# A change to a kernel

A Trainium2 kernel in raw Bass. Each change is traced through the code before it is run; then its result is given, and at the end why.

## The inputs

The reference program's inputs, by name, type and shape:

~~~text
x: float32 [8, 128, 128]
ctx_1024: float32 [8, 120, 128]
mask_BxSxS2_bf0: bool [8, 128, 120]
L0_attn_ln_g: float32 [128]
L0_attn_ln_b: float32 [128]
L0_attn_w_qkvb: float32 [128, 512]
L0_attn_b_qkvb: float32 [512]
L0_attn_w_out: float32 [128, 128]
L0_attn_b_out: float32 [128]
L0_xattn_Wq: float32 [128, 1024]
L0_xattn_Wk: float32 [128, 1024]
L0_xattn_Wv: float32 [128, 1024]
L0_xattn_Wr: float32 [128, 1024]
L0_xattn_ub_w: float32 [64]
L0_xattn_vb_w: float32 [64]
L0_xattn_head_w: float32 [128, 16]
L0_xattn_Wo: float32 [1024, 128]
L0_xattn_ln_g: float32 [128]
L0_xattn_ln_b: float32 [128]
L0_ffn_Wg: float32 [128, 8]
L0_ffn_W1: float32 [8, 128, 176]
L0_ffn_W2: float32 [8, 128, 176]
L0_ffn_W3: float32 [8, 176, 128]
L0_ffn_Ws1: float32 [128, 352]
L0_ffn_Ws2: float32 [128, 352]
L0_ffn_Ws3: float32 [352, 128]
~~~

## The kernel

This version passes the check below. Parts that the changes do not touch are left out, as marked.

~~~python
import concourse.bass as bass
from concourse import mybir
from contextlib import ExitStack
B, T, C = 8, 128, 128
NH, DH = 16, 8
CH = 32
NC = T // CH
J = 120
XH, DK = 16, 64
PAIRS = XH // 2
# ... lines 11 to 17 stand in the diff
HCH = EXP + EXP // 2 + 3
BANK = 512
# ... lines 20 to 30 stand in the diff
    ctx = ExitStack()
    with ctx:
        def sb(name, shape, dt=fp32):
            return ctx.enter_context(nc.sbuf_tensor(name, shape, dt))
        def sem(name):
            return ctx.enter_context(nc.semaphore(name))
        hk = sb("hk", [128, PAIRS, B, J])
        hv = sb("hv", [J, B, XH * DK])
        xs = sb("xs", [128, B, C])
        qn = sb("qn", [128, B, C])
        qT = sb("qT", [128, B * T])
# ... lines 42 to 56 stand in the diff
        mv = sb("mv", [128, B, 2])
        rs = sb("rs", [128, B])
        var = sb("var", [128, B])
# ... lines 60 to 67 stand in the diff
        region = sb("region", [128, REGION])
        at = [0]
        def cut(*shape, p=128):
            n = 1
            for s in shape:
                n *= s
            assert at[0] + n <= REGION, at[0] + n
            a = region[0:p, at[0]:at[0] + n]
            at[0] += n
            names = "abcd"[:len(shape)]
            if len(shape) == 1:
                return a
            return a.rearrange(f"p ({' '.join(names)}) -> p {' '.join(names)}",
                               **dict(zip(names, shape)))
# ... lines 82 to 96 left out
        ctxT_s = cut(B, J)
        sq = z.rearrange("p b t -> p (b t)")
        attT = sq
# ... lines 100 to 113 stand in the diff
        hid = cut(HCH, GT)
        gact = cut(4, GT)
        y3 = cut(B, C)
# ... lines 117 to 119 left out
        ps = ctx.enter_context(nc.psum_tensor("ps", [128, 8, BANK], fp32))
        ld = {n: sem("ld_" + n) for n in
# ... lines 122 to 155 left out
        mask_ready = sem("mask_ready")
        relb_ps = sem("relb_ps")
        relb_ready = sem("relb_ready")
        x2_ps = sem("x2_ps")
        qn_ready = sem("qn_ready")
        qnT_ps = sem("qnT_ps")
        qT_ready = sem("qT_ready")
# ... lines 163 to 171 stand in the diff
        pT_ps = sem("pT_ps")
        pT_ready = sem("pT_ready")
# ... lines 174 to 181 stand in the diff
        z3_ready = sem("z3_ready")
        z3T_ps = sem("z3T_ps")
        z3T_ready = sem("z3T_ready")
        route_ps = sem("route_ps")
        logits_ready = sem("logits_ready")
        route_sub = sem("route_sub")
        route_exp = sem("route_exp")
        up_ps = sem("up_ps")
        act_ready = sem("act_ready")
        hid_ready = sem("hid_ready")
        down_ps = sem("down_ps")
        down_used = sem("down_used")
        stored = sem("stored")
        vec = sem("vec")
        pool_own = sem("pool_own")
# ... lines 197 to 217 stand in the diff
            for h in range(2):
                sp.dma_start(xs[:, h * GB:(h + 1) * GB, :],
                             x[h * GB:(h + 1) * GB, :, :].rearrange("b t c -> t b c")).then_inc(ld[f"x{h}"], 16)
            sp.dma_start(ident[:, :], consts[:, 0:128]).then_inc(ld["ident"], 16)
            sp.dma_start(wqkvb_s, w_qkvb).then_inc(ld["wqkvb"], 16)
            sp.dma_start(same_head[:, :], consts[:, 128:256]).then_inc(ld["same"], 16)
            sp.dma_start(sel.rearrange("p a b -> p (a b)"), consts[:, 256:256 + DH * 128]).then_inc(ld["sel"], 16)
            sp.dma_start(rows_s[:, :, :].rearrange("p a c -> p (a c)"),
                         rows.rearrange("a c -> (a c)").partition_broadcast(128)).then_inc(ld["rows"], 16)
            sp.dma_start(WrT_s[:, :, :], WrT).then_inc(ld["Wr"], 16)
            sp.dma_start(ctxT_s, ctxT).then_inc(ld["ctx"], 16)
# ... lines 229 to 241 stand in the diff
            for b in range(B):
                sp.wait_ge(down_used, 3 * (b + 1))
                sp.dma_start(out[b, :, :], y3[:, b, :]).then_inc(stored, 16)
            sp.wait_ge(stored, 16 * B)
        @block.gpsimd
        def _(pool):
            nc.gpsimd.memset(neg_half[:, :], -0.5).then_inc(pool_own, 1)
            pool.wait_ge(pool_own, 1)
            def inverse_roots(i, g):
                pool.wait_ge(var_ready, i + 1)
                nc.gpsimd.tensor_tensor(rs[:, g * GB:(g + 1) * GB], var[:, g * GB:(g + 1) * GB],
                                        neg_half[:, 0:GB], ALU.pow).then_inc(rs_ready, 1)
# ... lines 254 to 263 left out
            nc.gpsimd.tensor_tensor(kkv[:, :, 0:T - 1], kv[:, :, 0:T - 1], kv[:, :, 1:T],
                                    ALU.mult).then_inc(kk_ready, 1)
            pool.wait_ge(ld["rows"], 16)
            nc.gpsimd.tensor_tensor(xs[:, :, :], xs[:, :, :],
                                    rows_s[:, 0:1, :].to_broadcast([128, B, C]), ALU.add).then_inc(base_ready, 1)
            pool.wait_ge(ld["mask"], 16)
# ... lines 270 to 278 stand in the diff
            act.wait_ge(ld["cols"], 16)
            for h in range(2):
                act.wait_ge(zT_ps, h + 1)
                nc.scalar.activation(nT[:, h * GT:(h + 1) * GT], ps[:, h, :], ACT.Identity,
                                     scale=cols_s[:, 0:1], bias=cols_s[:, 1:2]).then_inc(nT_ready, 1)
            for h in range(2):
                act.wait_ge(k_ps, h + 1)
                nc.scalar.activation(sq[:, h * GT:(h + 1) * GT], ps[:, 2 + h, :], ACT.Square,
                                     bias=cols_s[:, 3:4]).then_inc(sq_ready, 1)
                nc.scalar.activation(kT[:, h * GT:(h + 1) * GT], ps[:, 2 + h, :], ACT.Identity,
                                     bias=cols_s[:, 3:4]).then_inc(kT_ready, 1)
# ... lines 290 to 332 left out
            for h in range(2):
                act.wait_ge(beta_ps, h + 1)
                nc.scalar.activation(beta[:, h * GT:(h + 1) * GT], ps[:, 6 + h, :], ACT.Tanh,
                                     bias=small[:, 0:1], scale=0.5).then_inc(beta_ready, 1)
            spread_out(kx, 0, 1)
            for h in range(2):
                act.wait_ge(v_ps, h + 1)
                nc.scalar.activation(vT[:, h * GT:(h + 1) * GT], ps[:, h, :], ACT.Identity,
                                     bias=cols_s[:, 4:5]).then_inc(v_ready, 1)
# ... lines 342 to 345 left out
            for h in range(2):
                act.wait_ge(q_ps, h + 1)
                nc.scalar.activation(qT[:, h * GT:(h + 1) * GT], ps[:, 6 + h, :], ACT.Identity,
                                     bias=cols_s[:, 2:3]).then_inc(q_ready, 1)
# ... lines 350 to 352 left out
            for r in range(2):
                nc.scalar.activation(relb[:, r:XH:2], ps[:, 6 + r, r:XH:2], ACT.Copy).then_inc(relb_ready, 1)
# ... lines 355 to 361 left out
            att_out(1)
            chunk_out(3)
            att_out(2)
# ... lines 365 to 441 stand in the diff
            norms = [0]
            def own(ins):
                ins.then_inc(vec, 1)
                count[0] += 1
            def settle():
                dve.wait_ge(vec, count[0])
# ... lines 448 to 526 left out
            for t in range(T):
# ... lines 528 to 543 left out
                if s == CH - 1:
                    dve.wait_ge(scan_step, done + (3 if t < T - 1 else 2))
                    dve.wait_ge(spread_ev, 4 * c + 4)
                    nc.vector.tensor_tensor(qx[:, c % 2, :, :, :], hist[:, :, :, 0:DH], qx[:, c % 2, :, :, :],
                                            ALU.mult).then_inc(scan_done, 1)
            dve.wait_ge(base_ready, 1)
            for g in range(NG):
                b0, b1 = g * GB, (g + 1) * GB
                dve.wait_ge(x2_ps, g + 1)
                own(nc.vector.tensor_tensor(xs[:, b0:b1, :], xs[:, b0:b1, :],
                                            ps[:, g, :].rearrange("p (b c) -> p b c", b=GB), ALU.add))
                settle()
                stats(xs, b0, b1)
                aggregate(b0, b1)
# ... lines 558 to 580 stand in the diff
                elif stage == 2:
                    variance(b0, b1)
                elif stage == 3:
                    normalise(qn, qn, b0, b1, 7 + 2 * g)
                elif stage == 4:
                    settle()
                    own(nc.vector.tensor_tensor(qn[:, b0:b1, :], qn[:, b0:b1, :],
                                                rows_s[:, 1:2, :].to_broadcast([128, GB, C]), ALU.mult))
                elif stage == 5:
                    settle()
                    own(nc.vector.tensor_tensor(qn[:, b0:b1, :], qn[:, b0:b1, :],
                                                rows_s[:, 2:3, :].to_broadcast([128, GB, C]), ALU.add))
                elif stage == 6:
                    settle()
                    own(nc.vector.tensor_tensor(xs[:, b0:b1, :], xs[:, b0:b1, :], qn[:, b0:b1, :], ALU.add))
                elif stage == 7:
                    settle()
                    stats(xs, b0, b1)
                elif stage == 8:
                    aggregate(b0, b1)
                elif stage == 9:
                    variance(b0, b1)
                else:
                    normalise(qn, xs, b0, b1, 8 + 2 * g, z3_ready)
# ... lines 605 to 611 stand in the diff
                top1 = rt[:, 3, :, 0:1].to_broadcast([128, GB, EXP])
                top2 = rt[:, 3, :, 1:2].to_broadcast([128, GB, EXP])
                settle()
                if stage == 0:
                    dve.wait_ge(logits_ready, g + 1)
                    for b in range(GB):
                        own(nc.vector.max(rt[:, 3, b, :], rt[:, 0, b, :]))
                elif stage == 1:
                    nc.vector.tensor_tensor(rt[:, 1, :, :], logit, top1, ALU.subtract).then_inc(route_sub, 1)
# ... lines 621 to 639 left out
                elif stage == 9:
                    dve.wait_ge(route_exp, g + 1)
# ... lines 642 to 649 left out
            ROUTE = 13
            def hidden(g, i):
                u = g * HCH + i
# ... lines 653 to 659 stand in the diff
                    u = b * 3 + m
                    bank = 4 + u % 3
                    dve.wait_ge(down_ps, u + 1)
                    if m == 0:
                        nc.vector.tensor_tensor(y3[:, b, :], ps[:, bank, 0:C], xs[:, b, :],
                                                ALU.add).then_inc(down_used, 1)
# ... lines 666 to 668 left out
                    for e in range(4):
# ... lines 670 to 673 left out
                        ins = nc.vector.scalar_tensor_tensor(
                            y3[:, b, :], ps[:, bank, e * C:(e + 1) * C], pw[:, b, ex:ex + 1],
                            y3[:, b, :], ALU.mult, ALU.add)
                        if e == 3:
# ... lines 678 to 728 stand in the diff
                    if stage < POST:
                        post(1, stage)
            logits(1)
# ... lines 732 to 740 left out
        def _(pe):
# ... lines 742 to 837 left out
            for b in range(B):
                ins = nc.tensor.transpose(ps[:, b // GB, (b % GB) * C:(b % GB + 1) * C],
                                          attT[:, b * T:(b + 1) * T], ident[:, :])
                if b % GB == GB - 1:
                    ins.then_inc(x2_ps, 1)
# ... lines 843 to 927 stand in the diff
                for bl in range(GB):
                    b = g * GB + bl
                    tok = slice(bl * T, (bl + 1) * T)
                    for m in range(3):
                        u = b * 3 + m
                        bank = 4 + u % 3
# ... lines 934 to 950 left out
                        ins.then_inc(down_ps, 1)
            queries(0)
# ... lines 953 to 1023 stand in the diff
            down(0)
            for i in range(HCH):
                up(1, i)
            down(1)
def _layout(i):
    import numpy as np
    a = {k: np.asarray(v) for k, v in i.items()}
    def heads(w):
        return np.ascontiguousarray(w.reshape(C, DK, XH).transpose(0, 2, 1).reshape(C, XH * DK))
# ... lines 1033 to 1042 stand in the diff
    sel = np.stack([same * (p[:, None] % DH == j) for j in range(DH)], 1).astype(np.float32)
    consts = np.concatenate([ident, same, sel.reshape(128, DH * 128)], 1)
    def up(w, ws):
        o = np.zeros((C, HCH, 128), np.float32)
        o[:, :EXP] = w[:, :, :128].transpose(1, 0, 2)
        for e in range(EXP):
            r = 64 * (e % 2)
            o[:, EXP + e // 2, r:r + REST] = w[e, :, 128:]
        o[:, 12] = ws[:, 0:128]
        o[:, 13] = ws[:, 128:256]
        o[:, 14, :SHID - 256] = ws[:, 256:]
        return o
# ... lines 1055 to 1064 left out
    cols = np.stack([a["L0_attn_ln_g"], a["L0_attn_ln_b"], bq[0], bq[1], bq[2], bq[3],
                     twice(a["L0_xattn_ub_w"]), twice(a["L0_xattn_vb_w"])], 1)
    rows = np.stack([a["L0_attn_b_out"], a["L0_xattn_ln_g"], a["L0_xattn_ln_b"]])
# ... lines 1068 to 1079 stand in the diff
def kernel(**inputs):
    import numpy as np
    import concourse.bacc as bacc
# ... lines 1083 to 1095 left out
~~~

## The check

Each version is built for the chip and then run in the instruction-level simulator with its race detector on. The run must end, and the outputs must be finite and agree with the reference within bounds. A version can fail by a data race, a semaphore race, a deadlock, NaN or inf, wrong values, a read of memory that it has not written, or a refusal by the build. The simulator fills memory that was never written with NaN and refuses most reads of bytes that still belong to an earlier tile.

## Change 1, to the kernel above

~~~diff
--- before.py
+++ after.py
@@ -11,7 +11,6 @@
 GB = 4
 NG = B // GB
 GT = GB * T
-NREL = T + J - 1
 EXP, HID = 8, 176
 REST = HID - 128
 SHID = 352
@@ -20,11 +19,12 @@
 LN_EPS = 1e-5
 NORM_EPS = 1e-6
 SCALE = float(C) ** -0.5
-NEG = -1.0e9
-def layer(nc, x, ctxT, maskT, w_qkvb, w_out, cols, rows, consts, Wq, Wk, Wv, WrT, Wo, head_w, rel_tab,
+NEG = -2.0 ** 60
+def layer(nc, x, ctxT, mask, w_qkvb, w_out, cols, rows, consts, Wq, Wk, Wv, WrT, Wo, head_w, rot_tab,
           Wg, W1, W2, W3, out):
     fp32 = mybir.dt.float32
     u8 = mybir.dt.uint8
+    bf16 = mybir.dt.bfloat16
     ALU = mybir.AluOpType
     ACT = mybir.ActivationFunctionType
     AX = mybir.AxisListType.X
@@ -42,15 +42,16 @@
         Wq_s = sb("Wq_s", [128, XH * DK])
         WrT_s = sb("WrT_s", [128, PAIRS, C])
         Wo_s = sb("Wo_s", [128, PAIRS, C])
-        rel_s = sb("rel_s", [128, NREL])
+        turn_s = sb("turn_s", [128, 2 * T + J])
         ident = sb("ident", [128, 128])
         same_head = sb("same_head", [128, 128])
         hw_s = sb("hw_s", [128, XH])
         Wg_s = sb("Wg_s", [128, EXP])
         rows_s = sb("rows_s", [128, 3, C])
         cols_s = sb("cols_s", [128, 8])
-        maskadd = sb("maskadd", [J, B, T])
-        mask_s = sb("mask_s", [J, B, T], u8)
+        maskadd = sb("maskadd", [128, B, J], bf16)
+        mask_s = sb("mask_s", [128, B, J], u8)
+        ident_b = sb("ident_b", [128, 128], bf16)
         small = sb("small", [128, 16])
         relb = sb("relb", [128, XH])
         st = sb("st", [128, B, 6])
@@ -60,8 +61,8 @@
         neg_half = sb("neg_half", [128, B])
         nmax = sb("nmax", [128, XH * B])
         rsum = sb("rsum", [128, XH * B])
-        gate = sb("gate", [128, GB, XH])
-        rden = sb("rden", [128, XH])
+        gate = sb("gate", [128, B, XH])
+        rden = sb("rden", [128, 2, GB])
         rt = sb("rt", [128, 12, GB, EXP])
         pw = sb("pw", [128, B, EXP])
         REGION = 26624
@@ -100,14 +101,12 @@
         kk = xn.rearrange("p b t -> p (b t)")
         gT = kk
         at[0] = 0
-        wrel = cut(T, GB * XH)
-        relT = cut(GB * XH, T, p=J)
-        hqu = cut(PAIRS, GT)
-        pbuf = cut(4, 4, J)
-        pT = cut(4, 4, T, p=J)
-        osc = cut(XH * DK)
-        oT = cut(PAIRS, T)
-        at[0] = 0
+        hqu = cut(4, GT)
+        wsw = cut(2, GT)
+        wrot = cut(4, GT)
+        pbuf = cut(4, GB, J)
+        pT = cut(4, GB, T, p=J)
+        oT = cut(2, GB, T)
         W1_s = cut(HCH, 128)
         W2_s = cut(HCH, 128)
         W3_s = cut(HCH, C)
@@ -163,9 +162,10 @@
         hq_ps = sem("hq_ps")
         hq_ev = sem("hq_ev")
         w_ps = sem("w_ps")
-        w_ev = sem("w_ev")
-        rel_ps = sem("rel_ps")
-        rel_ev = sem("rel_ev")
+        w_swapped = sem("w_swapped")
+        w_sines = sem("w_sines")
+        w_cosines = sem("w_cosines")
+        w_ready = sem("w_ready")
         s_ps = sem("s_ps")
         max_ready = sem("max_ready")
         p_ready = sem("p_ready")
@@ -174,8 +174,8 @@
         o_ps = sem("o_ps")
         gate_ps = sem("gate_ps")
         gate_t = sem("gate_t")
-        osc_ready = sem("osc_ready")
-        oT_ps = sem("oT_ps")
+        identb_ready = sem("identb_ready")
+        p_scaled = sem("p_scaled")
         oT_ready = sem("oT_ready")
         y_ps = sem("y_ps")
         y_ready = sem("y_ready")
@@ -197,21 +197,22 @@
         CTX_UNITS = [("k", g, p) for g in range(NG) for p in range(PAIRS)] + \
                     [("v", b, h) for b in range(B) for h in range(2)]
         CTX_SPLIT = 16
-        NU = GB * 4
-        TURN, VALUES = 2, 3
-        STEPS = NU + 7
-        SCALE_AT, OT_AT, Y_AT, SUM_AT = (5, 7), (7, 8), 9, 10
-        def due(i, at):
-            return (i - at) // 4 if i >= at and (i - at) % 4 == 0 and (i - at) // 4 < GB else None
-        def hq_bank(g, p):
-            return 4 + p % 4 if g == 0 else p % 3
-        def head(q4, h):
-            return 8 * (q4 // 2) + 2 * h + q4 % 2
+        NU = NG * XH
+        NP = NU // 2
+        SCORES, SCALED, TURN, VALUES, LAST = 3, 4, 5, 6, 7
+        STEPS = NU + LAST
+        HALF = XH - 1 + LAST
+        POST_AT = {HALF + 1: (0, 1), HALF + 2: (2,), HALF + 3: (3, 4), HALF + 4: (5, 6), HALF + 5: (7, 8),
+                   HALF + 6: (9,), HALF + 7: (10,)}
+        Z3_AT = HALF + 8
+        ROUTE_AT = Z3_AT + 1
+        UP_FROM = max(NU, Z3_AT + 1)
+        UP_EARLY = STEPS - UP_FROM
+        S_BANK, W_BANK, HQ_BANK, PT_BANK, O_BANK, Y_BANK, MISC = 0, 2, 3, 4, 5, 6, 7
+        def up_bank(u):
+            return 2 if u < 3 or u % 2 == 0 else 0
         def expert(m, e):
             return 2 * e + m - 1
-        HQ_EARLY = 4
-        UP_FROM = NU + 2
-        UP_EARLY = STEPS - UP_FROM
         block = ctx.enter_context(nc.Block())
         @block.sync
         def _(sp):
@@ -229,13 +230,13 @@
             sp.dma_start(Wk_s, Wk).then_inc(ld["Wk"], 16)
             sp.dma_start(Wv_s, Wv).then_inc(ld["Wv"], 16)
             sp.dma_start(wout_s, w_out).then_inc(ld["wout"], 16)
-            sp.dma_start(mask_s[:, :, :], maskT).then_inc(ld["mask"], 16)
+            sp.dma_start(mask_s[:, :, :], mask).then_inc(ld["mask"], 16)
             sp.dma_start(Wq_s[:, :], Wq).then_inc(ld["Wq"], 16)
-            sp.dma_start(rel_s[:, :], rel_tab).then_inc(ld["tail"], 16)
+            sp.dma_start(turn_s[:, :], rot_tab).then_inc(ld["tail"], 16)
             sp.dma_start(hw_s[:, :], head_w).then_inc(ld["tail"], 16)
             sp.dma_start(Wg_s[:, :], Wg).then_inc(ld["tail"], 16)
             sp.dma_start(Wo_s[:, :, :], Wo).then_inc(ld["Wo"], 16)
-            sp.wait_ge(rel_ps, NG * T // 8)
+            sp.wait_ge(x2_ps, NG)
             sp.dma_start(W1_s, W1).then_inc(ld["moe"], 16)
             sp.dma_start(W2_s, W2).then_inc(ld["moe"], 16)
             sp.dma_start(W3_s, W3).then_inc(ld["moe"], 16)
@@ -270,9 +271,16 @@
             nc.gpsimd.tensor_scalar(maskadd[:, :, :], mask_s[:, :, :], NEG, None, ALU.mult).then_inc(mask_ready, 1)
             for i in range(4, 6):
                 inverse_roots(i, i % 2)
-            for g in range(NG):
-                inverse_roots(6 + 2 * g, g)
-                inverse_roots(7 + 2 * g, g)
+            for k in range(NU):
+                pool.wait_ge(w_sines, k + 1)
+                pool.wait_ge(w_cosines, k + 1)
+                nc.gpsimd.tensor_tensor(wrot[:, k % 4, :], wrot[:, k % 4, :], wsw[:, k % 2, :],
+                                        ALU.add).then_inc(w_ready, 1)
+                for stage in POST_AT.get(k, ()):
+                    if stage in (2, 9):
+                        inverse_roots(6 + stage // 9, 0)
+            for i in range(8, 10):
+                inverse_roots(i, 1)
         @block.scalar
         def _(act):
             act.dma_start(cols_s[:, :], cols).then_inc(ld["cols"], 16)
@@ -365,77 +373,80 @@
             att_out(3)
             def queries_out(g):
                 act.wait_ge(qnT_ps, g + 1)
-                nc.scalar.activation(qT[:, g * GT:(g + 1) * GT], ps[:, 2 + g, :], ACT.Copy).then_inc(qT_ready, 1)
-            def hq_out(g, p):
-                act.wait_ge(hq_ps, g * PAIRS + p + 1)
-                nc.scalar.activation(hqu[:, p, :], ps[:, hq_bank(g, p), :], ACT.Identity,
+                nc.scalar.activation(qT[:, g * GT:(g + 1) * GT], ps[:, MISC if g else W_BANK, :],
+                                     ACT.Copy).then_inc(qT_ready, 1)
+            def hq_out(pair):
+                act.wait_ge(hq_ps, pair + 1)
+                if pair >= 4:
+                    act.wait_ge(s_ps, 2 * (pair - 4) + 2)
+                nc.scalar.activation(hqu[:, pair % 4, :], ps[:, HQ_BANK, :], ACT.Identity,
                                      scale=SCALE, bias=small[:, 1:2]).then_inc(hq_ev, 1)
+            def swap(k):
+                n = k % XH
+                act.wait_ge(w_ps, k + 1)
+                if k >= 2:
+                    act.wait_ge(w_ready, k - 1)
+                for r in (0, 64):
+                    ins = nc.scalar.activation(wsw[r:r + 64, k % 2, :], ps[64 - r:128 - r, W_BANK, :],
+                                               ACT.Identity, bias=relb[64 - r:128 - r, n:n + 1])
+                ins.then_inc(w_swapped, 1)
+            def exponentials(k):
+                act.wait_ge(max_ready, k + 1)
+                if k >= 4:
+                    act.wait_ge(pT_ps, k - 3)
+                for b in range(GB):
+                    c = GB * k + b
+                    ins = nc.scalar.activation(pbuf[:, k % 4, b, :], ps[:, S_BANK + k % 2, b * J:(b + 1) * J],
+                                               ACT.Exp, bias=nmax[:, c:c + 1], accum_out=rsum[:, c:c + 1])
+                ins.then_inc(p_ready, 1)
+            def outputs_out(pair):
+                act.wait_ge(o_ps, 2 * pair + 2)
+                if pair >= 2:
+                    act.wait_ge(y_ps, pair - 1)
+                nc.scalar.activation(oT[:, pair % 2, :, :], ps[:, O_BANK, :].rearrange("p (b i) -> p b i", b=GB),
+                                     ACT.Copy).then_inc(oT_ready, 1)
             def z3_out(g):
                 act.wait_ge(z3T_ps, g + 1)
-                nc.scalar.activation(qT[:, g * GT:(g + 1) * GT], ps[:, 4, :], ACT.Copy).then_inc(z3T_ready, 1)
+                nc.scalar.activation(qT[:, g * GT:(g + 1) * GT], ps[:, MISC, :], ACT.Copy).then_inc(z3T_ready, 1)
             def gate_act(g, i):
                 u = g * HCH + i
                 act.wait_ge(up_ps, u + 1)
                 if u >= 4:
                     act.wait_ge(hid_ready, u - 3)
-                nc.scalar.activation(gact[:, u % 4, :], ps[:, (u % 2) * 2, :], ACT.Silu).then_inc(act_ready, 1)
+                nc.scalar.activation(gact[:, u % 4, :], ps[:, up_bank(u), :], ACT.Silu).then_inc(act_ready, 1)
+            def route_exponentials(g):
+                act.wait_ge(route_sub, g + 1)
+                nc.scalar.activation(rt[:, 2, :, :], rt[:, 1, :, :], ACT.Exp).then_inc(route_exp, 1)
+            nc.scalar.activation(ident_b[:, :], ident[:, :], ACT.Copy).then_inc(identb_ready, 1)
             queries_out(0)
-            for p in range(PAIRS):
-                hq_out(0, p)
+            hq_out(0)
             queries_out(1)
-            for g in range(NG):
-                if g:
-                    for p in range(2 * HQ_EARLY, PAIRS):
-                        hq_out(g, p)
-                act.wait_ge(relb_ready, 2)
-                for n in range(XH):
-                    act.wait_ge(w_ps, g * XH + n + 1)
-                    nc.scalar.activation(
-                        wrel.rearrange("p i (b n) -> p b i n", n=XH)[:, :, :, n],
-                        ps[:, n % 4, :].rearrange("p (b i) -> p b i", b=GB),
-                        ACT.Identity, bias=relb[:, n:n + 1]).then_inc(w_ev, 1)
-                if g:
+            for s in range(STEPS):
+                if SCORES <= s < NU + SCORES:
+                    exponentials(s - SCORES)
+                if s < NU:
+                    swap(s)
+                if s == 1:
+                    act.wait_ge(gate_ps, 1)
+                    nc.scalar.activation(gate[:, :, :], ps[:, MISC, 0:B * XH].rearrange("p (b n) -> p b n", b=B),
+                                         ACT.Tanh, scale=0.5).then_inc(gate_t, 1)
+                if s % 2 == 1 and (s + 1) // 2 < NP:
+                    hq_out((s + 1) // 2)
+                if s >= VALUES and (s - VALUES) % 2 == 1 and s - VALUES < NU:
+                    outputs_out((s - VALUES) // 2)
+                if s == Z3_AT:
                     z3_out(0)
-                act.wait_ge(gate_ps, g + 1)
-                nc.scalar.activation(gate[:, :, :],
-                                     ps[:, 7, 128:128 + GB * XH].rearrange("p (b n) -> p b n", b=GB),
-                                     ACT.Tanh, scale=0.5).then_inc(gate_t, 1)
-                for i in range(STEPS):
-                    k = g * NU + i
-                    if i < NU:
-                        b, q4 = k // 4, k % 4
-                        act.wait_ge(max_ready, k + 1)
-                        if k >= 4:
-                            act.wait_ge(pT_ps, k - 3)
-                        for h in range(4):
-                            n = b * XH + head(q4, h)
-                            ins = nc.scalar.activation(pbuf[:, k % 4, h, :], ps[:, i % 3, h * J:(h + 1) * J],
-                                                       ACT.Exp, bias=nmax[:, 4 * k + h:4 * k + h + 1],
-                                                       accum_out=rsum[:, n:n + 1])
-                        ins.then_inc(p_ready, 1)
-                    if g == 1 and i == 9:
-                        act.wait_ge(route_sub, 1)
-                        nc.scalar.activation(rt[:, 2, :, :], rt[:, 1, :, :], ACT.Exp).then_inc(route_exp, 1)
-                    for h in range(2):
-                        if (bl := due(i, OT_AT[h])) is not None:
-                            b = g * GB + bl
-                            act.wait_ge(oT_ps, 2 * b + h + 1)
-                            nc.scalar.activation(oT[:, 4 * h:4 * h + 4, :],
-                                                 ps[:, 7, :].rearrange("p (a i) -> p a i", a=4),
-                                                 ACT.Copy).then_inc(oT_ready, 1)
-                    if g == 0 and NU <= i < NU + HQ_EARLY:
-                        hq_out(1, 2 * (i - NU))
-                        hq_out(1, 2 * (i - NU) + 1)
-                    if g == 1 and i >= UP_FROM:
-                        gate_act(0, i - UP_FROM)
+                if s == ROUTE_AT + 2:
+                    route_exponentials(0)
+                if s >= UP_FROM:
+                    gate_act(0, s - UP_FROM)
             for i in range(UP_EARLY, HCH):
                 gate_act(0, i)
             z3_out(1)
             for i in range(HCH):
                 gate_act(1, i)
                 if i == 3:
-                    act.wait_ge(route_sub, 2)
-                    nc.scalar.activation(rt[:, 2, :, :], rt[:, 1, :, :], ACT.Exp).then_inc(route_exp, 1)
+                    route_exponentials(1)
         @block.vector
         def _(dve):
             count = [0]
@@ -558,23 +569,47 @@
                 variance(b0, b1)
             for g in range(NG):
                 normalise(qn, xs, g * GB, (g + 1) * GB, 5 + g, qn_ready)
-            def scale_half(b, h):
-                bl, hs = b % GB, slice(8 * h, 8 * h + 8)
-                own(nc.vector.reciprocal(rden[:, hs], rsum[:, b * XH + 8 * h:b * XH + 8 * h + 8]))
+            def maximum(k):
+                dve.wait_ge(s_ps, k + 1)
+                nc.vector.tensor_reduce(nmax[:, GB * k:GB * k + GB],
+                                        ps[:, S_BANK + k % 2, 0:GB * J].rearrange("p (b j) -> p b j", b=GB),
+                                        AX, ALU.max, negate=True).then_inc(max_ready, 1)
+            def denominators(k):
+                dve.wait_ge(p_ready, k + 1)
+                own(nc.vector.reciprocal(rden[:, k % 2, :], rsum[:, GB * k:GB * k + GB]))
+            def gate_over_denominator(k):
+                g, n = k // XH, k % XH
                 settle()
-                own(nc.vector.tensor_tensor(gate[:, bl, hs], gate[:, bl, hs], rden[:, hs], ALU.mult))
+                own(nc.vector.tensor_tensor(rden[:, k % 2, :], rden[:, k % 2, :],
+                                            gate[:, g * GB:(g + 1) * GB, n], ALU.mult))
+            def scale_rows(k):
                 settle()
-                dve.wait_ge(o_ps, 4 * b + 2 * h + 2)
-                if b >= 1:
-                    dve.wait_ge(oT_ps, 2 * (b - 1) + h + 1)
-                nc.vector.tensor_tensor(
-                    osc[:, h * BANK:(h + 1) * BANK].rearrange("p (n d) -> p n d", d=DK),
-                    ps[:, 5 + h, :].rearrange("p (n d) -> p n d", d=DK),
-                    gate[:, bl, hs].unsqueeze(2).to_broadcast([128, 8, DK]), ALU.mult).then_inc(osc_ready, 1)
+                nc.vector.tensor_tensor(pbuf[:, k % 4, :, :], pbuf[:, k % 4, :, :],
+                                        rden[:, k % 2, :].unsqueeze(2).to_broadcast([128, GB, J]),
+                                        ALU.mult).then_inc(p_scaled, 1)
+            def table(i):
+                return turn_s[:, i * T:(i + 1) * T].unsqueeze(1).to_broadcast([128, GB, T])
+            def sines(k):
+                n = k % XH
+                dve.wait_ge(w_swapped, k + 1)
+                if k >= 4:
+                    dve.wait_ge(s_ps, k - 3)
+                nc.vector.scalar_tensor_tensor(wrot[:, k % 4, :].rearrange("p (b i) -> p b i", b=GB),
+                                               ps[:, W_BANK, :].rearrange("p (b i) -> p b i", b=GB),
+                                               relb[:, n:n + 1], table(0), ALU.add, ALU.mult).then_inc(w_sines, 1)
+            def cosines(k):
+                v = wsw[:, k % 2, :].rearrange("p (b i) -> p b i", b=GB)
+                nc.vector.tensor_tensor(v, v, table(1), ALU.mult).then_inc(w_cosines, 1)
+            def turned_out(k):
+                dve.wait_ge(pT_ps, k + 1)
+                if k >= 4:
+                    dve.wait_ge(o_ps, k - 3)
+                nc.vector.tensor_copy(pT[:, k % 4, :, :], ps[0:J, PT_BANK, :].rearrange("p (b i) -> p b i", b=GB)
+                                      ).then_inc(pT_ready, 1)
             def post(g, stage):
                 b0, b1 = g * GB, (g + 1) * GB
                 if stage == 0:
-                    dve.wait_ge(y_ready, b1)
+                    dve.wait_ge(y_ready, g + 1)
                     stats(qn, b0, b1)
                 elif stage == 1:
                     aggregate(b0, b1)
@@ -605,7 +640,7 @@
             POST = 11
             def logits(g):
                 dve.wait_ge(route_ps, g + 1)
-                nc.vector.tensor_copy(rt[:, 0, :, :], ps[:, 4, 0:GB * EXP].rearrange("p (b e) -> p b e", b=GB)
+                nc.vector.tensor_copy(rt[:, 0, :, :], ps[:, MISC, 0:GB * EXP].rearrange("p (b e) -> p b e", b=GB)
                                       ).then_inc(logits_ready, 1)
             def route(g, stage):
                 logit = rt[:, 0, :, :]
@@ -653,7 +688,7 @@
                 dve.wait_ge(act_ready, u + 1)
                 if i == 0 and g:
                     dve.wait_ge(down_ps, g * GB * 3)
-                nc.vector.tensor_tensor(hid[:, i, :], gact[:, u % 4, :], ps[:, (u % 2) * 2 + 1, :],
+                nc.vector.tensor_tensor(hid[:, i, :], gact[:, u % 4, :], ps[:, up_bank(u) + 1, :],
                                         ALU.mult).then_inc(hid_ready, 1)
             def experts_sum(b):
                 for m in range(3):
@@ -678,51 +713,48 @@
                             ins.then_inc(down_used, 1)
                         else:
                             own(ins)
-            for g in range(NG):
-                if g:
-                    for stage in range(POST):
-                        post(0, stage)
-                dve.wait_ge(mask_ready, 1)
-                for i8 in range(T // 8):
-                    u = g * (T // 8) + i8
-                    dve.wait_ge(rel_ps, u + 1)
-                    nc.vector.tensor_tensor(
-                        relT[:, :, 8 * i8:8 * i8 + 8].rearrange("p (b n) i -> p i b n", b=GB),
-                        ps[0:J, i8 % 4, :].rearrange("p (i b n) -> p i b n", i=8, b=GB),
-                        maskadd[:, g * GB:(g + 1) * GB, 8 * i8:8 * i8 + 8]
-                        .rearrange("p b i -> p i b").unsqueeze(3).to_broadcast([J, 8, GB, XH]),
-                        ALU.add).then_inc(rel_ev, 1)
-                if g:
+            def attended(g):
+                b0, b1 = g * GB, (g + 1) * GB
+                dve.wait_ge(y_ps, (g + 1) * PAIRS)
+                nc.vector.tensor_tensor(qn[:, b0:b1, :], qn[:, b0:b1, :],
+                                        ps[:, Y_BANK, :].rearrange("p (b c) -> p b c", b=GB),
+                                        ALU.add).then_inc(y_ready, 1)
+            dve.wait_ge(ld["tail"], 48)
+            dve.wait_ge(relb_ready, 2)
+            for s in range(STEPS):
+                if SCORES <= s < NU + SCORES:
+                    maximum(s - SCORES)
+                k = s - SCALED
+                scaling = 0 <= k < NU
+                if s == SCALED:
+                    dve.wait_ge(gate_t, 1)
+                    own(nc.vector.tensor_scalar(gate[:, :, :], gate[:, :, :], 0.5, 0.5, ALU.mult, ALU.add))
+                if scaling:
+                    denominators(k)
+                if s < NU:
+                    sines(s)
+                if scaling:
+                    gate_over_denominator(k)
+                if s < NU:
+                    cosines(s)
+                if scaling:
+                    scale_rows(k)
+                if TURN <= s < NU + TURN:
+                    turned_out(s - TURN)
+                if s == HALF:
+                    attended(0)
+                for stage in POST_AT.get(s, ()):
+                    post(0, stage)
+                if s == ROUTE_AT:
                     logits(0)
-                dve.wait_ge(gate_t, g + 1)
-                own(nc.vector.tensor_scalar(gate[:, :, :], gate[:, :, :], 0.5, 0.5, ALU.mult, ALU.add))
-                settle()
-                for i in range(STEPS):
-                    k = g * NU + i
-                    if i < NU:
-                        dve.wait_ge(s_ps, k + 1)
-                        nc.vector.tensor_reduce(nmax[:, 4 * k:4 * k + 4],
-                                                ps[:, i % 3, 0:4 * J].rearrange("p (h j) -> p h j", h=4),
-                                                AX, ALU.max, negate=True).then_inc(max_ready, 1)
-                    if TURN <= i < NU + TURN:
-                        kt = k - TURN
-                        dve.wait_ge(pT_ps, kt + 1)
-                        if kt >= 4:
-                            dve.wait_ge(o_ps, kt - 3)
-                        nc.vector.tensor_copy(pT[:, kt % 4, :, :],
-                                              ps[0:J, 3 + kt % 2, :].rearrange("p (h i) -> p h i", h=4)
-                                              ).then_inc(pT_ready, 1)
-                    for h in range(2):
-                        if (bl := due(i, SCALE_AT[h])) is not None:
-                            scale_half(g * GB + bl, h)
-                    if (bl := due(i, SUM_AT)) is not None:
-                        b = g * GB + bl
-                        dve.wait_ge(y_ps, b + 1)
-                        nc.vector.tensor_tensor(qn[:, b, :], qn[:, b, :], ps[:, 7, 0:C], ALU.add).then_inc(y_ready, 1)
-                    if g and 2 <= i < 2 + ROUTE:
-                        route(0, i - 2)
-                    if g and i >= UP_FROM:
-                        hidden(0, i - UP_FROM)
+                for stage in (2 * (s - ROUTE_AT - 1), 2 * (s - ROUTE_AT - 1) + 1):
+                    if 0 <= stage < ROUTE:
+                        route(0, stage)
+                if s >= UP_FROM:
+                    hidden(0, s - UP_FROM)
+            for stage in range(2 * (STEPS - ROUTE_AT - 1), ROUTE):
+                route(0, stage)
+            attended(1)
             for i in range(UP_EARLY, HCH):
                 hidden(0, i)
                 for stage in (2 * (i - UP_EARLY), 2 * (i - UP_EARLY) + 1):
@@ -843,85 +875,94 @@
             def queries(g):
                 for bl in range(GB):
                     pe.wait_ge(qn_ready, g * GB + bl + 1)
-                    ins = nc.tensor.transpose(ps[:, 2 + g, bl * T:(bl + 1) * T], qn[:, g * GB + bl, :], ident[:, :])
+                    ins = nc.tensor.transpose(ps[:, MISC if g else W_BANK, bl * T:(bl + 1) * T],
+                                              qn[:, g * GB + bl, :], ident[:, :])
                 ins.then_inc(qnT_ps, 1)
-            def hq_project(g, p):
-                back = 4 if g == 0 else 3
-                if p >= back:
-                    pe.wait_ge(hq_ev, g * PAIRS + p - back + 1)
-                nc.tensor.matmul(ps[:, hq_bank(g, p), :], Wq_s[:, p * 128:(p + 1) * 128],
+            def hq_project(pair):
+                g, p = pair // PAIRS, pair % PAIRS
+                if pair:
+                    pe.wait_ge(hq_ev, pair)
+                nc.tensor.matmul(ps[:, HQ_BANK, :], Wq_s[:, p * 128:(p + 1) * 128],
                                  qT[:, g * GT:(g + 1) * GT], start=True, stop=True).then_inc(hq_ps, 1)
-            def scores(g, i):
-                k = g * NU + i
-                b, q4 = k // 4, k % 4
-                bl = b % GB
-                if i >= 3:
-                    pe.wait_ge(p_ready, k - 2)
-                for h in range(4):
-                    n = head(q4, h)
-                    r = 64 * (n % 2)
-                    nc.tensor.matmul(ps[:, i % 3, h * J:(h + 1) * J], relT[:, bl * XH + n, :],
-                                     ident[0:J, 0:J], is_transpose=True, start=True, stop=False)
-                    ins = nc.tensor.matmul(ps[:, i % 3, h * J:(h + 1) * J],
-                                           hqu[r:r + 64, n // 2, bl * T:(bl + 1) * T],
-                                           hk[r:r + 64, n // 2, b, :], start=False, stop=True)
+            def relative(k):
+                n, r = k % XH, 64 * (k % 2)
+                pe.wait_ge(hq_ev, k // 2 + 1)
+                if k:
+                    pe.wait_ge(w_swapped, k)
+                    pe.wait_ge(w_sines, k)
+                nc.tensor.matmul(ps[:, W_BANK, :], WrT_s[r:r + 64, n // 2, :], hqu[r:r + 64, (k // 2) % 4, :],
+                                 start=True, stop=True).then_inc(w_ps, 1)
+            def scores(k):
+                g, n, r = k // XH, k % XH, 64 * (k % 2)
+                bank = S_BANK + k % 2
+                pe.wait_ge(w_ready, k + 1)
+                if k >= 2:
+                    pe.wait_ge(p_ready, k - 1)
+                nc.tensor.matmul(ps[:, bank, 0:GB * J], ident_b[:, :], maskadd[:, g * GB:(g + 1) * GB, :],
+                                 start=True, stop=False)
+                for bl in range(GB):
+                    tok = slice(bl * T, (bl + 1) * T)
+                    nc.tensor.matmul(ps[:, bank, bl * J:(bl + 1) * J], wrot[:, k % 4, tok], turn_s[:, 2 * T:],
+                                     start=False, stop=False)
+                    ins = nc.tensor.matmul(ps[:, bank, bl * J:(bl + 1) * J], hqu[r:r + 64, (k // 2) % 4, tok],
+                                           hk[r:r + 64, n // 2, g * GB + bl, :],
+                                           start=False, stop=(bl == GB - 1))
                 ins.then_inc(s_ps, 1)
             def turn(k):
-                pe.wait_ge(p_ready, k + 1)
-                if k >= 2:
-                    pe.wait_ge(pT_ready, k - 1)
-                for h in range(4):
-                    ins = nc.tensor.transpose(ps[0:J, 3 + k % 2, h * T:(h + 1) * T], pbuf[:, k % 4, h, :],
+                pe.wait_ge(p_scaled, k + 1)
+                if k:
+                    pe.wait_ge(pT_ready, k)
+                for bl in range(GB):
+                    ins = nc.tensor.transpose(ps[0:J, PT_BANK, bl * T:(bl + 1) * T], pbuf[:, k % 4, bl, :],
                                               ident[:, :])
                 ins.then_inc(pT_ps, 1)
             def values(k):
-                b, q4 = k // 4, k % 4
+                g, n, r = k // XH, k % XH, 64 * (k % 2)
                 pe.wait_ge(pT_ready, k + 1)
-                if b >= 1 and q4 % 2 == 0:
-                    pe.wait_ge(osc_ready, 2 * (b - 1) + q4 // 2 + 1)
-                for h in range(4):
-                    n = head(q4, h)
-                    ins = nc.tensor.matmul(ps[:, 5 + n // 8, (n % 8) * DK:(n % 8 + 1) * DK],
-                                           pT[:, k % 4, h, :], hv[:, b, n * DK:(n + 1) * DK],
+                if k % 2 == 0 and k:
+                    pe.wait_ge(oT_ready, k // 2)
+                for bl in range(GB):
+                    ins = nc.tensor.matmul(ps[r:r + 64, O_BANK, bl * T:(bl + 1) * T],
+                                           hv[:, g * GB + bl, n * DK:(n + 1) * DK], pT[:, k % 4, bl, :],
                                            start=True, stop=True)
                 ins.then_inc(o_ps, 1)
-            def turn_outputs(b, h):
-                pe.wait_ge(osc_ready, 2 * b + h + 1)
-                if h:
-                    pe.wait_ge(oT_ready, 2 * b + h)
-                elif b:
-                    pe.wait_ge(y_ready, b)
-                if b % GB == 0:
-                    pe.wait_ge(gate_t, b // GB + 1)
-                for p in range(4):
-                    ins = nc.tensor.transpose(ps[:, 7, p * T:(p + 1) * T],
-                                              osc[:, (4 * h + p) * 128:(4 * h + p + 1) * 128], ident[:, :])
-                ins.then_inc(oT_ps, 1)
-            def last_product(b):
-                pe.wait_ge(oT_ready, 2 * b + 2)
-                for p in range(PAIRS):
-                    ins = nc.tensor.matmul(ps[:, 7, 0:C], oT[:, p, :], Wo_s[:, p, :],
-                                           start=(p == 0), stop=(p == PAIRS - 1))
+            def last_product(pair):
+                g, p = pair // PAIRS, pair % PAIRS
+                pe.wait_ge(oT_ready, pair + 1)
+                if g and p == 0:
+                    pe.wait_ge(y_ready, g)
+                for bl in range(GB):
+                    ins = nc.tensor.matmul(ps[:, Y_BANK, bl * C:(bl + 1) * C], oT[:, pair % 2, bl, :],
+                                           Wo_s[:, p, :], start=(p == 0 and bl == 0),
+                                           stop=(p == PAIRS - 1 and bl == GB - 1))
                 ins.then_inc(y_ps, 1)
+            def gates():
+                for b in range(B):
+                    ins = nc.tensor.matmul(ps[:, MISC, b * XH:(b + 1) * XH], qT[:, b * T:(b + 1) * T], hw_s[:, :],
+                                           start=True, stop=True)
+                ins.then_inc(gate_ps, 1)
             def turn_z3(g):
                 for bl in range(GB):
                     pe.wait_ge(z3_ready, g * GB + bl + 1)
-                    ins = nc.tensor.transpose(ps[:, 4, bl * T:(bl + 1) * T], qn[:, g * GB + bl, :], ident[:, :])
+                    ins = nc.tensor.transpose(ps[:, MISC, bl * T:(bl + 1) * T], qn[:, g * GB + bl, :], ident[:, :])
                 ins.then_inc(z3T_ps, 1)
             def route(g):
                 pe.wait_ge(z3T_ready, g + 1)
                 for bl in range(GB):
                     b = g * GB + bl
-                    ins = nc.tensor.matmul(ps[:, 4, bl * EXP:(bl + 1) * EXP], qT[:, b * T:(b + 1) * T], Wg_s[:, :],
+                    ins = nc.tensor.matmul(ps[:, MISC, bl * EXP:(bl + 1) * EXP], qT[:, b * T:(b + 1) * T], Wg_s[:, :],
                                            start=True, stop=True)
                 ins.then_inc(route_ps, 1)
             def up(g, i):
                 u = g * HCH + i
-                if u >= 2:
-                    pe.wait_ge(hid_ready, u - 1)
-                nc.tensor.matmul(ps[:, (u % 2) * 2, :], W1_s[:, i, :], qT[:, g * GT:(g + 1) * GT],
+                if u:
+                    pe.wait_ge(hid_ready, u if u < 3 else u - 1)
+                if u == 3:
+                    pe.wait_ge(p_ready, NU)
+                bank = up_bank(u)
+                nc.tensor.matmul(ps[:, bank, :], W1_s[:, i, :], qT[:, g * GT:(g + 1) * GT],
                                  start=True, stop=True)
-                nc.tensor.matmul(ps[:, (u % 2) * 2 + 1, :], W2_s[:, i, :], qT[:, g * GT:(g + 1) * GT],
+                nc.tensor.matmul(ps[:, bank + 1, :], W2_s[:, i, :], qT[:, g * GT:(g + 1) * GT],
                                  start=True, stop=True).then_inc(up_ps, 1)
             def down(g):
                 pe.wait_ge(hid_ready, (g + 1) * HCH)
@@ -953,71 +994,40 @@
             pe.wait_ge(ld["Wq"], 16)
             pe.wait_ge(ld["Wo"], 16)
             pe.wait_ge(ld["tail"], 48)
+            pe.wait_ge(identb_ready, 1)
+            pe.wait_ge(mask_ready, 1)
             pe.wait_ge(qT_ready, 1)
-            for p in range(PAIRS):
-                hq_project(0, p)
+            hq_project(0)
             queries(1)
-            pe.wait_ge(qT_ready, 2)
-            for g in range(NG):
-                if g:
-                    for p in range(2 * HQ_EARLY, PAIRS):
-                        hq_project(g, p)
-                    pe.wait_ge(pT_ready, g * NU)
-                pe.wait_ge(hq_ev, (g + 1) * PAIRS)
-                for n in range(XH):
-                    r = 64 * (n % 2)
-                    if n >= 4:
-                        pe.wait_ge(w_ev, g * XH + n - 3)
-                    nc.tensor.matmul(ps[:, n % 4, :], WrT_s[r:r + 64, n // 2, :], hqu[r:r + 64, n // 2, :],
-                                     start=True, stop=True).then_inc(w_ps, 1)
-                if g:
+            for s in range(STEPS):
+                if SCORES <= s < NU + SCORES:
+                    scores(s - SCORES)
+                if s < NU:
+                    relative(s)
+                if s == 1:
+                    pe.wait_ge(qT_ready, 2)
+                    gates()
+                if TURN <= s < NU + TURN:
+                    turn(s - TURN)
+                if s % 2 == 1 and (s + 1) // 2 < NP:
+                    hq_project((s + 1) // 2)
+                if s >= LAST and (s - LAST) % 2 == 1:
+                    last_product((s - LAST) // 2)
+                if VALUES <= s < NU + VALUES:
+                    values(s - VALUES)
+                if s == Z3_AT:
                     turn_z3(0)
-                pe.wait_ge(w_ev, (g + 1) * XH)
-                for i in range(T):
-                    if i % 8 == 0 and i >= 32:
-                        pe.wait_ge(rel_ev, g * (T // 8) + i // 8 - 3)
-                    ins = nc.tensor.matmul(ps[0:J, (i // 8) % 4, (i % 8) * 64:(i % 8 + 1) * 64],
-                                           rel_s[:, T - 1 - i:T - 1 - i + J], wrel[:, i, :],
-                                           start=True, stop=True)
-                    if i % 8 == 7:
-                        ins.then_inc(rel_ps, 1)
-                if g:
+                if s == ROUTE_AT:
                     route(0)
-                    pe.wait_ge(y_ready, g * GB)
-                for bl in range(GB):
-                    b = g * GB + bl
-                    ins = nc.tensor.matmul(ps[:, 7, 128 + bl * XH:128 + (bl + 1) * XH],
-                                           qT[:, b * T:(b + 1) * T], hw_s[:, :], start=True, stop=True)
-                ins.then_inc(gate_ps, 1)
-                pe.wait_ge(rel_ev, (g + 1) * (T // 8))
-                if g:
-                    pe.wait_ge(logits_ready, 1)
-                for i in range(STEPS):
-                    k = g * NU + i
-                    if i < NU:
-                        scores(g, i)
-                    if TURN <= i < NU + TURN:
-                        turn(k - TURN)
-                    if VALUES <= i < NU + VALUES:
-                        values(k - VALUES)
-                    for h in range(2):
-                        if (bl := due(i, OT_AT[h])) is not None:
-                            turn_outputs(g * GB + bl, h)
-                    if (bl := due(i, Y_AT)) is not None:
-                        last_product(g * GB + bl)
-                    if g == 0 and NU <= i < NU + HQ_EARLY:
-                        if i == NU:
-                            pe.wait_ge(p_ready, NU)
-                        hq_project(1, 2 * (i - NU))
-                        hq_project(1, 2 * (i - NU) + 1)
-                    if g == 1 and i >= UP_FROM:
-                        if i == UP_FROM:
-                            pe.wait_ge(ld["moe"], 48)
-                            pe.wait_ge(p_ready, NG * NU)
-                            pe.wait_ge(pT_ready, NG * NU)
-                        up(0, i - UP_FROM)
+                if s == UP_FROM:
+                    pe.wait_ge(ld["moe"], 48)
+                    pe.wait_ge(w_swapped, NU)
+                    pe.wait_ge(w_sines, NU)
+                if s >= UP_FROM:
+                    up(0, s - UP_FROM)
             for i in range(UP_EARLY, HCH):
                 up(0, i)
+            pe.wait_ge(logits_ready, 1)
             turn_z3(1)
             route(1)
             pe.wait_ge(logits_ready, 2)
@@ -1033,10 +1043,11 @@
     def by_pair(w):
         return np.ascontiguousarray(w.reshape(DK, PAIRS, 2, C).transpose(2, 0, 1, 3).reshape(128, PAIRS, C))
     freq = (1.0 / 10000.0 ** (np.arange(0, C, 2, dtype=np.float32) / np.float32(C))).astype(np.float32)
-    pos = np.arange(T - 1, -J, -1).astype(np.float32)
-    ang = pos[:, None] * freq[None, :]
-    emb = np.stack([np.sin(ang) * np.float32(0.1 * C), np.cos(ang) * np.float32(0.1 * C)], -1)
-    rel = np.ascontiguousarray(emb.reshape(NREL, C).T.astype(np.float32))
+    ang = freq.astype(np.float64)[:, None] * np.arange(T)[None, :]
+    sin, cos = np.sin(ang), np.cos(ang)
+    key = 0.1 * C * np.concatenate([cos, sin])[:, :J]
+    rot = np.concatenate([np.concatenate([sin, sin]), np.concatenate([cos, -cos]), key], 1).astype(np.float32)
+    halves = np.concatenate([np.arange(0, C, 2), np.arange(1, C, 2)])
     p = np.arange(128)
     ident = (p[:, None] == p[None, :]).astype(np.float32)
     same = (p[:, None] // DH == p[None, :] // DH).astype(np.float32)
@@ -1068,12 +1079,12 @@
     return {
         "x": a["x"],
         "ctxT": np.ascontiguousarray(a["ctx_1024"].transpose(2, 0, 1)),
-        "maskT": np.ascontiguousarray(a["mask_BxSxS2_bf0"].transpose(2, 0, 1)),
+        "mask": np.ascontiguousarray(a["mask_BxSxS2_bf0"].transpose(1, 0, 2)),
         "w_qkvb": a["L0_attn_w_qkvb"], "w_out": a["L0_attn_w_out"], "cols": cols, "rows": rows,
         "consts": consts,
         "Wq": heads(a["L0_xattn_Wq"]), "Wk": heads(a["L0_xattn_Wk"]), "Wv": heads(a["L0_xattn_Wv"]),
-        "WrT": by_pair(np.ascontiguousarray(a["L0_xattn_Wr"].T)),
-        "Wo": by_pair(a["L0_xattn_Wo"]), "head_w": a["L0_xattn_head_w"], "rel_tab": rel,
+        "WrT": by_pair(np.ascontiguousarray(a["L0_xattn_Wr"][halves].T)),
+        "Wo": by_pair(a["L0_xattn_Wo"]), "head_w": a["L0_xattn_head_w"], "rot_tab": rot,
         "Wg": a["L0_ffn_Wg"], "W1": up(a["L0_ffn_W1"], a["L0_ffn_Ws1"]),
         "W2": up(a["L0_ffn_W2"], a["L0_ffn_Ws2"]), "W3": w3,
     }
~~~

### Trace

1. Hunks in order.
   - Constants: `NREL` goes, `NEG = -2.0 ** 60`, and bf16 is added.
   - SBUF: `turn_s`, bf16 `maskadd` as [128, B, J], `ident_b`, new `gate`/`rden` shapes.
   - Region: new cuts, with `at[0] = 0` before `W1_s` removed.
   - Semaphores and schedule constants change, and PSUM banks are named.
   - SP: the MoE load now waits on `x2_ps`. Pool: the loop adds `wrot` and `wsw`.
   - ACT, DVE and PE: new pipelines of NU = 32 units.
   - Host: rotation tables, `halves`, mask layout.

2. Space. Region floats: hqu 2048, wsw 1024, wrot 2048, pbuf 1920, pT 2048, oT 1024 = 10112. HCH = 8+4+3 = 15, so W1, W2 and W3 take 5760, hid 7680, gact 2048, y3 1024 = 16512. The total is 26624 = REGION, which the assert in `cut` accepts. Outside the region, maskadd falls from 4096 to 1920 bytes while turn_s grows by 516 and ident_b adds 256, so SBUF shrinks.

3. Does the early `W1_s` DMA hit live first-phase data at floats 10112 to 15872? `sp.wait_ge(x2_ps, NG)` needs both transpose groups of `attT`. They follow the left-out PE phase, and the Trainium skill's tensor page states that matmuls complete in program order, so earlier PE reads are finished. `attT` comes through `att_out`. The exact first-phase cuts are not printed; no printed reader follows x2. The new MoE area no longer overlaps hqu to oT.

4. Rotation. The old column `T-1-i+j` has position i-j. With s, c the sine and cosine weights: s·sin(i-j)+c·cos(i-j) = cos j(s·sin i + c·cos i) + sin j(c·sin i − s·cos i). `halves` puts s in partitions 0-63. `sines` gives [s sin, c sin]; `swap` gives [c, s], and the table [cos, -cos] gives [c cos, -s cos]. `key` is [cos, sin] times 0.1C. The signs agree. The table width 376 equals 2T+J.

5. `swap(k)`: does ACT read `relb` without its old `relb_ready` wait? The first swap waits `w_ps` 1; `relative(0)` waits `hq_ev` 1, made by `hq_out(0)`, later on ACT than the relb writes. ACT's strict FIFO and this chain close it. DVE now has `dve.wait_ge(relb_ready, 2)`. `ident_b` reads `ident` after ACT has consumed PE transposes that used it.

6. W_BANK and wrot. ACT reads bank 2, then `sines` waits `w_swapped` k+1, so the two readers are serial. `relative(k+1)` waits for both. wsw slot k%2: `swap(2)` waits `w_ready` 1, meaning unit 0 was added. wrot slot: `sines(4)` waits `s_ps` 1, so scores(0) read it. Pool waits for both products. All operands are SBUF for Pool, and `sines` has only one PSUM tensor.

7. Scores. A bf16 matmul with start=True writes 480 columns and clears the bank's bits; the later start=False matmuls add to columns whose bits are set. Each operand pair shares a dtype. The moving operand is [128,4,120] against a flat 480-column output: equal counts, contiguous. Masked entries are about -2^60 and exp gives 0; a fully masked row gives equal values, as before. bf16 holds -2^60 exactly. Bank k%2: scores(2) waits `p_ready` 1, and exp follows the maximum.

8. Softmax scaling. Columns c = 4k+b reach 127 of 128. `denominators` waits `p_ready`; the gate factor and `scale_rows` each `settle()` first. pbuf slot: exponentials(4) waits `pT_ps` 1. turn(k) waits `p_scaled` k+1 and `pT_ready` k for its single bank. pT slot: `turned_out(4)` waits `o_ps` 1.

9. Values. Even k writes partitions 0-63 and odd k 64-127 of bank 5. Each start=True result needs no later accumulation. values(2) waits `oT_ready` 1. The partition is parity·64+d, matching `by_pair` for Wo. Y bank: one start at p=0, bl=0; other column blocks find clear bits and overwrite, then accumulate. last_product(8) waits `y_ready` 1, after `attended(0)`. oT slot 0 for pair 2 waits `y_ps` 1.

10. Deadlock check. HALF = 22, Z3_AT = 30, ROUTE_AT = 31, UP_FROM = 32, STEPS = 39, UP_EARLY = 7. Middle step s=22:
    - PE scores(19) needs exp(17) from ACT step 20.
    - relative(22) needs pair 11 from ACT step 21, and swap(21).
    - turn(17) needs scale_rows(17) from DVE step 21.
    - last_product(7) needs outputs_out(7) from ACT step 21, which waited values(15) in PE step 21.
    - DVE maximum(19), ACT exp(19), swap(22), DVE sines(22) follow in that order.
    - `attended(0)` waits `y_ps` 8, given by this PE step.

    At s=0 only relative, swap and sines run. Step 1 adds gates, after `qT_ready` 2, and hq_project(1). At s=38 last_product(15) and up(0,6) run.

11. Pool stages: at k=24 it waits `var_ready` 7, issued by DVE stage 2 at s=24 after cosines(24); normalise at s=25 gets `rs_ready` 7. Stage 9 at 28 and stage 10 at 29 match. Roots 8 and 9 come after the loop, for post(1).

12. MISC bank 7: qnT(1) is read before gates; gates are read long before turn_z3(0), through `w_swapped`. route(0) waits `z3T_ready` 1, and turn_z3(1) waits `logits_ready` 1. Route stages 0-12 run at s=32 to 38; ACT's route exp at s=33 needs stage 1, done at s=32.

13. Up. u=0,1,2 use banks 2/3, each waiting `hid_ready` u. u=3 moves to 0/1 and waits `p_ready` 32, so exp(31) has left them. u=4 waits `hid_ready` 3; u=5 waits 4. Before u=0, `w_swapped` 32 and `w_sines` 32 are required, and relative(31) waited `hq_ev` 16, so bank 3 is free. down(0) takes bank 6 after `hid_ready` 15, which follows `attended(1)` on DVE. Banks 4 and 5 were drained by then.

14. Weighing. No printed wait is short and no step waits on a later one. Residual risks are the builder's shape check on the mask matmul and the unprinted first-phase layout. The riskiest new access is the MoE DMA over first-phase floats, closed on the printed lines by `sp.wait_ge(x2_ps, NG)`. The forecast is a pass.

Verdict before the run: it passes the check (chance of passing: 80 in 100).

### Result

The version passed the check.

## Why change 1 passed

A near version failed with a data race:

~~~text
PsumBankConflict: PSUM bank conflict (core 0): Activation READ(ps) and the earlier DVE READ(ps) both use PSUM bank 2, partitions 64-95, and nothing orders them: the earlier instruction is DVE instruction #617 and engine Activation is only synchronized with DVE instructions through #616.
[cut]
~~~

From that version to this one:

~~~diff
--- before.py
+++ after.py
@@ -592,5 +592,5 @@
             def sines(k):
                 n = k % XH
-                dve.wait_ge(w_ps, k + 1)
+                dve.wait_ge(w_swapped, k + 1)
                 if k >= 4:
                     dve.wait_ge(s_ps, k - 3)
@@ -599,5 +599,4 @@
                                                relb[:, n:n + 1], table(0), ALU.add, ALU.mult).then_inc(w_sines, 1)
             def cosines(k):
-                dve.wait_ge(w_swapped, k + 1)
                 v = wsw[:, k % 2, :].rearrange("p (b i) -> p b i", b=GB)
                 nc.vector.tensor_tensor(v, v, table(1), ALU.mult).then_inc(w_cosines, 1)
@@ -907,5 +906,6 @@
                                      start=False, stop=False)
                     ins = nc.tensor.matmul(ps[:, bank, bl * J:(bl + 1) * J], hqu[r:r + 64, (k // 2) % 4, tok],
-                                           hk[r:r + 64, n // 2, g * GB + bl, :], start=False, stop=True)
+                                           hk[r:r + 64, n // 2, g * GB + bl, :],
+                                           start=False, stop=(bl == GB - 1))
                 ins.then_inc(s_ps, 1)
             def turn(k):
@@ -934,5 +934,6 @@
                 for bl in range(GB):
                     ins = nc.tensor.matmul(ps[:, Y_BANK, bl * C:(bl + 1) * C], oT[:, pair % 2, bl, :],
-                                           Wo_s[:, p, :], start=(p == 0 and bl == 0), stop=(p == PAIRS - 1))
+                                           Wo_s[:, p, :], start=(p == 0 and bl == 0),
+                                           stop=(p == PAIRS - 1 and bl == GB - 1))
                 ins.then_inc(y_ps, 1)
             def gates():
~~~

The easiest break is PSUM bank 2, `W_BANK`, which two engines read in every unit: ACT in `swap(k)`, which reads `ps[64 - r:128 - r, W_BANK, :]`, and DVE in `sines(k)`, which reads `ps[:, W_BANK, :]`.

This version orders them. `swap(k)` increments `w_swapped` on its second activation, and `sines(k)` begins with `dve.wait_ge(w_swapped, k + 1)`. The next unit is held as well: `relative(k)` waits `w_swapped` and `w_sines` to reach k before TensorE writes the bank again, and `swap(k)` waits for that matmul's `w_ps`.

The near version had `dve.wait_ge(w_ps, k + 1)` in `sines` and kept the `w_swapped` wait for `cosines`. Both readers then started from the same matmul. The message reports an Activation read and an earlier DVE read of bank 2, partitions 64-95, with nothing ordering them. Likely these are `swap` and `sines` of one unit; the message prints no names.

The deciding rule is in the message and also in the Trainium skill's PSUM page: two different engines on one bank and quadrant collide, reads against reads included. By that page the chip raises `PSUM_COLLISION` and colliding readers mostly get wrong data (not run here).

The trace in hindsight. The decisive step is 6: "ACT reads bank 2, then `sines` waits `w_swapped` k+1, so the two readers are serial". That is the line the near version lacked. Step 14 named another access, the MoE DMA, as riskiest.

Step 10 is false in "At s=0 only relative, swap and sines run": `cosines(0)` runs too, under `if s < NU`, and Pool adds unit 0. The deadlock conclusion stands.

Step 3 rested partly on left-out first-phase lines. The pass settles, for the simulator, that layout doubt and the builder's acceptance of the mask matmul.

To carry over. When a change makes two engines read the same PSUM bank and quadrant, check that a semaphore orders the two reads against each other; a common wait on the producing matmul does not.
